# Two mixture-of-experts layers with a gated recurrent layer between them

A Trainium2 kernel in raw Bass, and a series of changes to it. Each change is traced through the code, then its result is given.

Each of the two layers normalizes `xs`, splits it into high and low float16 halves, runs a shared expert over four groups of 512 tokens and routes every token to two of eight experts through 40 slot tiles of 128 rows. For a routed tile, GpSimd gathers rows, PE transposes them and multiplies by the chosen expert's weights, DVE adds the bias, ACT applies GELU, PE multiplies back, and DVE sums the result into `y`, which is scattered to DRAM. The routed tiles run in five bodies of eight, and alternate tiles use alternate halves of `h`, `up_sum`, `hs` and the PSUM bank pairs. The routed phase reuses the shared expert's storage: `h` and `up_sum` are views of `h_sh`, and `down` writes banks 4 and 5, where the shared output was summed. Semaphores counted per tile or per group order the engines, and `link` makes an engine wait for its own earlier instruction.

## The inputs

The reference program's inputs, by name, type and shape:

~~~text
L0_attn_x: float32 [4, 512, 128]
L0_attn_gamma: float32 [128]
L0_attn_beta: float32 [128]
L0_attn_Wg: float32 [128, 128]
L0_attn_bg: float32 [128]
L0_attn_Wc: float32 [128, 128]
L0_attn_bc: float32 [128]
L0_ffn_Wfc_s: float32 [128, 512]
L0_ffn_bfc_s: float32 [512]
L0_ffn_Wproj_s: float32 [512, 128]
L0_ffn_bproj_s: float32 [128]
L0_ffn_Wr: float32 [128, 8]
L0_ffn_Wfc: float32 [8, 128, 512]
L0_ffn_bfc: float32 [8, 512]
L0_ffn_Wproj: float32 [8, 512, 128]
L0_ffn_bproj: float32 [8, 128]
~~~

## The kernel

This version passes the check below. Parts that the changes do not touch are left out, as marked.

~~~python
from contextlib import ExitStack, contextmanager
import concourse.bass as bass
from concourse import mybir
F32 = mybir.dt.float32
F16 = mybir.dt.float16
I32 = mybir.dt.int32
ALU = mybir.AluOpType
ACT = mybir.ActivationFunctionType
AX = mybir.AxisListType
ds = bass.ds
P = 128
NB, T_SEQ, C = 4, 512, 128
N = NB * T_SEQ
NT = N // P
TG = T_SEQ // P
E = 8
HID = 512
J = HID // P
U = 8
G = -(-((2 * N + E * (P - 1)) // P) // U) * U
K = 2
KN = K * N
NC = K * NT
BODIES = G // U
AHEAD = 24
EPS = 1e-5
X_SCALE = 1024.0
TOP = 2.0 ** 14
TINY = 2.0 ** -40
BIG = 1e30
LAYERS = 2
GATE_BANKS = (6, 7, 0, 1)
BIAS_BANKS = (2, 3, 6, 7)
ACT_GATES = (((1,), (0, 1), (0, 1), (0, 1)), ((1,), (1,), (1,), (1,)))
assert G % U == 0 and C == P
def macaron(nc, x_in, gamma, beta, wg, bg, wc, bc, wfc_s, bfc_s, wproj_s, bproj_s, wr, wfc, bfc, wproj, bproj, out):
    x_rows = x_in.rearrange("b (t p) c -> p (b t) c", p=P)
    out_rows = out.rearrange("b (t p) c -> p (b t) c", p=P)
    xsplit_dram = [nc.dram_tensor(f"xsplit_{i}", (N, 2 * C), F16, kind="Internal").ap() for i in range(LAYERS)]
    routed_dram = [nc.dram_tensor(f"routed_{i}", (KN + G * P, C), F32, kind="Internal").ap() for i in range(LAYERS)]
    with ExitStack() as ctx:
        def sb(name, shape, dt=F32):
            return ctx.enter_context(nc.sbuf_tensor(name, shape, dt))
        def sem(name):
            return ctx.enter_context(nc.semaphore(name))
        ps = ctx.enter_context(nc.psum_tensor("ps", [P, 8 * 512], F32))
        def bank(b, n=512):
            return ps[:, b * 512:b * 512 + n]
# ... lines 49 to 115 left out
        total = sb("total", [P, E], F16)
        tiles_i = sb("tiles_i", [P, 2, E], I32)
        tiles = sb("tiles", [P, E])
        tile_end = sb("tile_end", [P, E])
        tile_start = sb("tile_start", [P, E])
        ones8 = sb("ones8", [P, E])
        slot_of = sb("slot_of", [P, E * NT])
        slot_k = sb("slot_k", [P, K, NT * E])
        slot = sb("slot", [P, NC])
        slot_i = sb("slot_i", [P, 3, NC], I32)
        slot_g = sb("slot_g", [P, NC], F16)
        slot_p = sb("slot_p", [P, NC], F16)
        in_tile = sb("in_tile", [P, NC, G], F16)
        in_tile_id = sb("in_tile_id", [P, NC, 2, G], F16)
        held = sb("held", [P, 2, G])
        row_id = sb("row_id", [P, G])
        rt = sb("rt", [P, 5, G])
        ended = sb("ended", [P, G, E])
        gather_row = sb("gather_row", [P, G], I32)
        scatter_row = sb("scatter_row", [P, G], I32)
        tile_expert = sb("tile_expert", [P, G], I32)
        h_sh = sb("h_sh", [P, J, T_SEQ])
        hs_sh = sb("hs_sh", [P, 2, J, T_SEQ], F16)
        xg = sb("xg", [P, G * 2 * C], F16)
        in_lane = xg[:, 0:NC * P].rearrange("p (n l) -> p n l", n=NC)
        xatt = xg[:, 0:2 * N].bitcast(F32)
        routed = wraw[:, 0:K * N]
        xgT = sb("xgT", [P, 2, 2 * P], F16)
        xgT32 = xgT[:, :, :].bitcast(F32)
        h = h_sh[:, 0:2]
        hs = hs_sh[:, :, :, :].rearrange("p s j t -> p j s t")[:, 0:2]
        up_sum = h_sh[:, 2:4]
        y_low = sb("y_low", [P, 2, C])
        y = sb("y", [P, U, C])
        att = wraw[:, K * N:K * N + 5 * 2 * T_SEQ].rearrange("p (k b t) -> p k b t", k=5, b=2)
        normT, zt, at_, bt, ht = (att[:, k] for k in range(5))
# ... lines 152 to 230 left out
        SMALL = 10
        block = ctx.enter_context(nc.Block())
        class Steps:
            def __init__(self, eng, own_sem):
                self.eng, self.own_sem, self.count, self.moving = eng, own_sem, 0, 0
            def link(self, ins):
                ins.then_inc(self.own_sem, 1)
                self.count += 1
                self.eng.wait_ge(self.own_sem, self.moving + self.count)
            @contextmanager
            def loop(self, trips, links):
                start = self.count
                with self.eng.Fori(0, trips) as i:
                    self.moving = i * links
                    yield i
                self.moving = 0
                assert self.count == start + links, (self.count - start, links)
                self.count = start + trips * links
        @block.sync
        def _(sp):
# ... lines 251 to 259 left out
            sp.dma_start(w2raw[:, 0:E], wproj.rearrange("e (j p) c -> p e j c", p=P)).then_inc(routed_loaded, 16)
            sp.dma_start(b1_all[:, :], bfc.rearrange("(a e) h -> a (e h)", a=1).broadcast_to([P, E * HID])
                         ).then_inc(b1_loaded, 16)
            for layer in range(LAYERS):
                with sp.Fori(0, NB) as g:
                    sp.wait_ge(xsplit_ready, layer * NB + g + 1)
                    sp.dma_start(xsplit_dram[layer][ds(g * T_SEQ, T_SEQ), :].rearrange("(t p) c -> p t c", p=P),
                                 xsplit[:, ds(g * TG, TG)].rearrange("p t s c -> p t (s c)")).then_inc(xsplit_stored, 16)
                for k in range(U):
                    sp.wait_ge(scattered[k], 16 * BODIES * (layer + 1))
                for g in range(NB):
                    for k in range(K):
# ... lines 272 to 274 left out
                                         "(t p) c -> p t c", p=P)).then_inc(routed_back[g], 16)
            with sp.Fori(0, NB) as g:
                sp.wait_ge(x_done, g + 1)
                sp.dma_start(out_rows[:, ds(g * TG, TG), :],
                             xs[:, ds(g * T_SEQ, T_SEQ)].rearrange("p (t c) -> p t c", c=C)).then_inc(out_stored, 16)
            sp.wait_ge(out_stored, 16 * NB)
            sp.wait_ge(xsplit_stored, 16 * NB * LAYERS)
        @block.gpsimd
        def _(pool):
            steps = Steps(pool, pool_step)
            pool.memset(ident[:, :], 0.0)
            pool.memset(before[:, :], 1.0)
            pool.memset(ones16[:, :], 1.0)
            pool.memset(ones_row[:, :], 1.0)
            pool.memset(ones8[:, :], 1.0)
            pool.memset(carry[:, :], 1.0)
            pool.memset(minus_half[:, :, :], -0.5)
            pool.memset(peak[:, :], 0.0)
            pool.memset(gates[:, :, E:E + 1], 0.5)
            pool.iota(rank8[:, :], [[-1, E]], base=E, channel_multiplier=0, allow_small_or_imprecise_dtypes=True)
            pool.iota(lane[:, :], [[1, P]], base=0, channel_multiplier=0, allow_small_or_imprecise_dtypes=True)
            pool.iota(slot_tile[:, :], [[1, G]], base=0, channel_multiplier=0, allow_small_or_imprecise_dtypes=True)
            pool.iota(pair_no[:, :], [[1, NC]], base=1, channel_multiplier=0, allow_small_or_imprecise_dtypes=True)
            pool.iota(own_lane[:, :], [[0, 1]], base=0, channel_multiplier=1, allow_small_or_imprecise_dtypes=True)
            steps.link(pool.iota(spare_row[:, :], [[P, G]], base=KN + P, channel_multiplier=1,
                                 allow_small_or_imprecise_dtypes=True))
            pool.memset(carry[:, :].rearrange("p (e t) -> p e t", e=E)[:, :, 0:1], 0.0)
            pool.affine_select(out=before[:, :], in_=before[:, :], compare_op=ALU.is_gt, fill=0.0, base=0,
                               pattern=[[1, P]], channel_multiplier=-1)
            steps.link(pool.affine_select(out=ident[:, :], in_=ident[:, :], compare_op=ALU.not_equal, fill=1.0,
                                          base=0, pattern=[[-1, P]], channel_multiplier=1))
            pool.tensor_copy(ident16[:, :], ident[:, :]).then_inc(consts_made, 1)
            def ln_rstd(layer, g):
                at = slice(g * TG, (g + 1) * TG)
                pool.wait_ge(var_ready, layer * NB + g + 1)
                steps.link(pool.tensor_scalar(veps[:, at], moments[:, at, 1], EPS, X_SCALE ** -2.0, ALU.add, ALU.mult))
                pool.tensor_tensor(rstd[:, at], veps[:, at], minus_half[:, 0], ALU.pow).then_inc(rstd_ready, 1)
            def att_rstd(g):
                at = slice(g * TG, (g + 1) * TG)
                pool.wait_ge(att_var_ready, g + 1)
                pool.tensor_tensor(att_r[:, :, at], att_q[:, :, at], minus_half[:, :, :], ALU.pow
                                   ).then_inc(att_rstd_ready, 1)
            for g in range(NB):
                ln_rstd(0, g)
            for layer in range(LAYERS):
# ... lines 320 to 325 left out
                def gather(i):
                    k, n = i % U, i // U
                    if layer * BODIES + n:
                        pool.wait_ge(gathered[k], 16 * (layer * BODIES + n))
                    pool.indirect_dma_start(
                        out=xg[:, i * 2 * C:(i + 1) * 2 * C], out_offset=None, in_=xsplit_dram[layer][:, :],
                        in_offset=bass.IndirectOffsetOnAxis(ap=gather_row[:, i:i + 1], axis=0),
                    ).then_inc(gathered[k], 16)
# ... lines 334 to 345 left out
                    def add_att(b):
                        at = slice(b * T_SEQ, (b + 1) * T_SEQ)
                        pool.wait_ge(xatt_ready, b + 1)
                        pool.tensor_tensor(xs[:, at], xs[:, at], xatt[:, at], ALU.add).then_inc(x_sum_ready, 1)
# ... lines 350 to 357 left out
        def _(act):
# ... lines 359 to 368 left out
            def ln_hi(layer, g):
                act.wait_ge(ln_ready, layer * NB + g + 1)
                act.copy(xsplit[:, g * TG:(g + 1) * TG, 0, :],
                         xn[:, g * T_SEQ:(g + 1) * T_SEQ].rearrange("p (t c) -> p t c", c=C)).then_inc(ln_high, 1)
            def move_xT(layer, g):
                act.wait_ge(xT_turned, layer * NB + g + 1)
                act.copy(xT32[:, :, g * (T_SEQ // 2):(g + 1) * (T_SEQ // 2)],
                         bank(4 + g % 2).rearrange("p (s t) -> p s t", s=2)).then_inc(xT_ready, 1)
# ... lines 377 to 381 left out
            for layer in range(LAYERS):
                def sh_act(g, j):
                    act.wait_ge(sh_up, layer * NB * J + g * J + j + 1)
                    act.activation(h_sh[:, j, :], bank(j), ACT.Gelu_apprx_tanh, scale=un[:, 0:1],
                                   bias=b1T[:, E * J + j:E * J + j + 1]).then_inc(sh_gelu, 1)
                def sh_hi(g, j):
                    if j < J - layer:
                        act.wait_ge(sh_gelu, layer * NB * J + g * J + j + 1)
                        act.activation(hs_sh[:, 0, j, :], h_sh[:, j, :], ACT.Identity,
                                       scale=scale_w[:, 2:3]).then_inc(sh_high, 1)
                def high_weights(which, q):
                    e = slice(q * E // NB, (q + 1) * E // NB)
                    act.wait_ge(scales_ready, 1)
                    if which == 0:
                        act.activation(w1[:, e, 0, :], w1raw[:, e], ACT.Identity,
                                       scale=scale_w[:, 4:5]).then_inc(weights_hi, 1)
                    else:
                        act.activation(w2[:, e, :, 0, :], w2raw[:, e], ACT.Identity,
                                       scale=scale_w[:, 5:6]).then_inc(weights_hi, 1)
# ... lines 401 to 405 left out
                act.activation(gap_tanh[:, :], gap[:, :], ACT.Tanh, scale=un[:, 5:6]).then_inc(gap_tanh_ready, 1)
                sh_act(0, 3)
                sh_hi(0, 2)
                sh_hi(0, 3)
                for g in range(1, NB):
                    sh_act(g, 0)
                    for j in range(J):
                        if j + 1 < J:
                            sh_act(g, j + 1)
                        sh_hi(g, j)
                    if layer == 0 and g <= 2:
                        for q in range(NB):
                            high_weights(g - 1, q)
                def gelu(i, par):
                    act.wait_ge(sum_ready, layer * G + i + 1)
                    for half in range(2):
                        at = slice(half * HID // 2, (half + 1) * HID // 2)
                        act.activation(h[:, par, at], up_sum[:, par, at], ACT.Gelu_apprx_tanh).then_inc(gelu_ready, 1)
                def move_xg(i, par):
                    act.wait_ge(xg_turned, layer * G + i + 1)
                    act.copy(xgT32[:, par, :], bank(6 + par, P)).then_inc(xgT_ready, 1)
                def high(i, par):
                    act.wait_ge(h_slots_turned, layer * G + i + 1)
                    act.activation(hs[:, par, 0, :], bank(2 + par), ACT.Identity,
                                   scale=scale_w[:, 6:7]).then_inc(high_ready, 1)
                def move_low(i, par):
                    act.wait_ge(down_ready, layer * G + i + 1)
                    act.copy(y_low[:, par, :], bank(4 + par)[:, C:2 * C]).then_inc(y_low_ready, 1)
                move_xg(0, 0)
                move_xg(1, 1)
                gelu(0, 0)
                move_xg(2, 0)
                gelu(1, 1)
                high(0, 0)
                move_xg(3, 1)
                with act.Fori(0, BODIES - 1) as n:
                    for k in range(U):
                        high(n * U + k + 1, (k + 1) % 2)
# ... lines 444 to 459 left out
                for g in range(NB):
                    act.wait_ge(routed_back[g], 16 * K * (layer + 1))
                    for k in ACT_GATES[layer][g]:
                        for t in range(g * TG, (g + 1) * TG):
                            at = slice(k * N + t * C, k * N + (t + 1) * C)
                            ins = act.activation(routed[:, at], routed[:, at], ACT.Identity,
                                                 scale=gate_un[:, k, t:t + 1])
                    ins.then_inc(products_ready, 1)
                if layer == 0:
                    def second_norm(b):
                        act.wait_ge(xatt_ready, b + 1)
                        for t in range(b * TG, (b + 1) * TG):
                            ins = act.activation(xn[:, t * C:(t + 1) * C], xatt[:, t * C:(t + 1) * C],
                                                 ACT.Identity, scale=att_r[:, 1, t:t + 1])
                        ins.then_inc(norm_ready, 1)
                    def move_norm(b):
                        act.wait_ge(norm_turned, b + 1)
                        act.activation(normT[:, b % 2], bank(0), ACT.Identity, scale=cols[:, 0:1],
                                       bias=cols[:, 1:2]).then_inc(normT_ready, 1)
                    def gate_tanh(b):
                        act.wait_ge(gates_in, b + 1)
                        act.activation(zh[:, b % 2], bank(1), ACT.Tanh, scale=0.5,
                                       bias=half_bg[:, 0:1]).then_inc(tanh_ready, 1)
                    def gates_z(b):
                        act.wait_ge(tanh_ready, b + 1)
                        if b >= 2:
                            act.wait_ge(hT_ready, b - 1)
                        act.activation(zt[:, b % 2], zh[:, b % 2], ACT.Copy, scale=0.5, bias=0.5)
                        act.activation(at_[:, b % 2], zh[:, b % 2], ACT.Copy, scale=-0.5,
                                       bias=0.5).then_inc(z_ready, 1)
# ... lines 490 to 511 left out
        def _(dve):
# ... lines 513 to 515 left out
            def add_stats(g):
                for t in range(g * TG, (g + 1) * TG):
                    ins = dve.bn_stats(bn[:, t, :], xs[:, t * C:(t + 1) * C])
                link(ins)
                for t in range(g * TG, (g + 1) * TG):
                    ins = dve.bn_aggr(moments[:, t, :], bn[:, t, :])
                return ins
            def normalize(dst, factor, g):
                for t in range(g * TG, (g + 1) * TG):
                    ins = dve.tensor_scalar(dst[:, t * C:(t + 1) * C], xs[:, t * C:(t + 1) * C], moments[:, t, 0:1],
                                            factor[:, t:t + 1], ALU.subtract, ALU.mult)
                return ins
            def ln_norm(layer, g):
                dve.wait_ge(rstd_ready, layer * NB + g + 1)
                normalize(xn, rstd, g).then_inc(ln_ready, 1)
            def ln_low(layer, g):
                dve.wait_ge(ln_high, layer * NB + g + 1)
                dve.tensor_tensor(xsplit[:, g * TG:(g + 1) * TG, 1, :],
                                  xn[:, g * T_SEQ:(g + 1) * T_SEQ].rearrange("p (t c) -> p t c", c=C),
                                  xsplit[:, g * TG:(g + 1) * TG, 0, :], ALU.subtract).then_inc(xsplit_ready, 1)
            def spread_peaks(n, first, rnd):
                dve.wait_ge(peaksT_ready, rnd)
                link(dve.tensor_reduce(peak_max[0:n, :], bank(7)[0:n, 0:P], AX.X, ALU.max))
                dve.tensor_scalar(peak_diag[0:n, 0:n], ident[0:n, 0:n], peak_max[0:n, 0:1], None,
                                  ALU.mult).then_inc(peak_diag_ready, 1)
                dve.wait_ge(peaks_spread, rnd)
                dve.tensor_copy(peak_all[:, first:first + n], bank(7, n))
                link(dve.tensor_copy(bound[:, first:first + n], bank(7, n)))
# ... lines 544 to 575 left out
            def split_shared():
                for raw, hi, lo, col in ((w1raw[:, E], w1[:, E, 0], w1[:, E, 1], 0),
                                         (w2raw[:, E], w2[:, E, :, 0], w2[:, E, :, 1], 1)):
                    link(dve.tensor_scalar(hi, raw, scale_w[:, col:col + 1], None, ALU.mult))
                    ins = dve.scalar_tensor_tensor(lo, raw, scale_w[:, col:col + 1], hi, ALU.mult, ALU.subtract)
                ins.then_inc(weights_split, 1)
            def routed_scales():
                spread_peaks(2, 4, 2)
                scales(4, 3, 2)
                dve.memset(pick[:, 2, 0:1], 0.0).then_inc(scales_ready, 1)
# ... lines 586 to 594 left out
            def sh_lo(layer, g, j):
                if layer and j == J - 1:
                    dve.wait_ge(sh_gelu, layer * NB * J + g * J + j + 1)
                    link(dve.tensor_scalar(hs_sh[:, 0, j, :], h_sh[:, j, :], scale_w[:, 2:3], None, ALU.mult))
                else:
                    dve.wait_ge(sh_high, layer * NB * J + g * (J - layer) + j + 1)
                dve.scalar_tensor_tensor(hs_sh[:, 1, j, :], h_sh[:, j, :], scale_w[:, 2:3], hs_sh[:, 0, j, :],
                                         ALU.mult, ALU.subtract).then_inc(sh_split, 1)
            def sh_add(layer, g):
                at = slice(g * T_SEQ, (g + 1) * T_SEQ)
                dve.wait_ge(sh_down, layer * NB + g + 1)
                dve.scalar_tensor_tensor(xs[:, at], bank(4 + g % 2), un[:, 4:5], xs[:, at], ALU.mult, ALU.add)
            def low_weights(which, q):
                e = slice(q * E // NB, (q + 1) * E // NB)
                dve.wait_ge(weights_hi, which * NB + q + 1)
                if which == 0:
                    return dve.scalar_tensor_tensor(w1[:, e, 1, :], w1raw[:, e], scale_w[:, 4:5], w1[:, e, 0, :],
                                                    ALU.mult, ALU.subtract)
                return dve.scalar_tensor_tensor(w2[:, e, :, 1, :], w2raw[:, e], scale_w[:, 5:6], w2[:, e, :, 0, :],
                                                ALU.mult, ALU.subtract)
            def shared_rest(layer):
                for g in range(1, NB):
                    for j in range(J):
                        sh_lo(layer, g, j)
                        if j == 1 and layer:
                            sh_add(layer, g - 1)
                    if layer == 0 and g <= 2:
                        for q in range(NB):
                            ins = low_weights(g - 1, q)
                    if layer == 0:
                        sh_add(layer, g - 1)
                if layer == 0:
                    ins.then_inc(weights_low, 1)
            def route(layer):
                dve.wait_ge(logits_ready, NB * (layer + 1))
                link(dve.tensor_reduce(logits[:, :, :],
                                       bank(7, NT * 2 * E).rearrange("p (t s e) -> p t e s", s=2, e=E),
                                       AX.X, ALU.add))
                choose(0, logits[:, :, :])
                link(dve.scalar_tensor_tensor(logits2[:, :, :], chosen[:, 0], -BIG, logits[:, :, :], ALU.mult,
                                              ALU.add))
                choose(1, logits2[:, :, :])
                dve.tensor_tensor(gap[:, :], best[:, 1, :], best[:, 0, :], ALU.subtract).then_inc(gap_ready, 1)
                link(dve.tensor_tensor(used[:, :].rearrange("p (e t) -> p t e", e=E), chosen[:, 0], chosen[:, 1],
                                       ALU.add))
                link(dve.tensor_tensor_scan(upto[:, :], carry[:, :], used[:, :], 0.0, ALU.mult, ALU.add))
                dve.tensor_copy(total[:, :].unsqueeze(2), upto[:, :].rearrange("p (e t) -> p e t", e=E)[:, :, NT - 1:NT])
                dve.tensor_tensor(ahead[:, :], upto[:, :], used[:, :], ALU.subtract).then_inc(used_ready, 1)
                make_gates(layer)
                sh_lo(layer, 0, 0)
                dve.wait_ge(rank_ready, layer + 1)
                link(dve.tensor_scalar(tiles_i[:, 0, :], bank(6)[:, P:P + E], float(P - 1), None, ALU.add))
                link(dve.tensor_scalar(tiles_i[:, 1, :], tiles_i[:, 0, :], 7, None, ALU.logical_shift_right))
                link(dve.tensor_copy(tiles[:, :], tiles_i[:, 1, :]))
                link(dve.tensor_tensor_scan(tile_end[:, :], ones8[:, :], tiles[:, :], 0.0, ALU.mult, ALU.add))
                link(dve.tensor_tensor(tile_start[:, :], tile_end[:, :], tiles[:, :], ALU.subtract))
                link(dve.scalar_tensor_tensor(slot_of[:, :].rearrange("p (e t) -> p e t", e=E),
                                              tile_start[:, :].unsqueeze(2).broadcast_to([P, E, NT]), float(P),
                                              bank(6, P).rearrange("p (e t) -> p e t", e=E), ALU.mult, ALU.add))
                sk = [slot_k[:, k, :].rearrange("p (t e) -> p t e", e=E) for k in range(K)]
# ... lines 655 to 661 left out
                link(dve.tensor_copy(slot_i[:, 0, :], slot[:, :]))
                dve.tensor_scalar(slot_i[:, 1, :], slot_i[:, 0, :], 7, None, ALU.logical_shift_right)
                link(dve.tensor_scalar(slot_i[:, 2, :], slot_i[:, 0, :], P - 1, None, ALU.bitwise_and))
                dve.tensor_copy(slot_g[:, :], slot_i[:, 1, :])
                link(dve.tensor_copy(slot_p[:, :], slot_i[:, 2, :]))
                dve.tensor_tensor(in_tile[:, :, :], slot_tile[:, :].unsqueeze(1).broadcast_to([P, NC, G]),
                                  slot_g[:, :].unsqueeze(2).broadcast_to([P, NC, G]), ALU.is_equal
                                  ).then_inc(in_tile_ready, 1)
                sh_lo(layer, 0, 1)
                dve.wait_ge(in_tile_ready, layer + 1)
                dve.tensor_scalar(in_tile_id[:, :, 1, :], in_tile[:, :, :], own_lane[:, 0:1], None, ALU.mult
                                  ).then_inc(lane_ids_ready, 1)
                for half in range(2):
                    at = slice(half * NC // 2, (half + 1) * NC // 2)
                    dve.tensor_tensor(in_lane[:, at, :], lane[:, :].unsqueeze(1).broadcast_to([P, NC // 2, P]),
                                      slot_p[:, at].unsqueeze(2).broadcast_to([P, NC // 2, P]), ALU.is_equal
                                      ).then_inc(in_lane_ready, 1)
                    sh_lo(layer, 0, 2 + half)
                link(dve.tensor_tensor(ended[:, :, :], slot_tile[:, :].unsqueeze(2).broadcast_to([P, G, E]),
                                       tile_end[:, :].unsqueeze(1).broadcast_to([P, G, E]), ALU.is_ge))
                link(dve.tensor_reduce(rt[:, 4, :], ended[:, :, :], AX.X, ALU.add))
                dve.tensor_scalar(tile_expert[:, :], rt[:, 4, :], float(E - 1), None, ALU.min
                                  ).then_inc(experts_ready, 1)
                dve.wait_ge(held_ready, layer + 1)
                link(dve.tensor_copy(held[:, :, :].rearrange("p s g -> p (s g)"), bank(6, 2 * G)))
                link(dve.scalar_tensor_tensor(row_id[:, :], held[:, 0, :], float(P), held[:, 1, :], ALU.mult, ALU.add))
                link(dve.tensor_scalar(rt[:, 0, :], row_id[:, :], -float(P), None, ALU.add))
                dve.tensor_scalar(rt[:, 1, :], rt[:, 0, :], float(N), -float(N), ALU.is_ge, ALU.mult)
                link(dve.scalar_tensor_tensor(rt[:, 2, :], rt[:, 0, :], 0.0, spare_row[:, :], ALU.is_lt, ALU.mult))
                dve.tensor_tensor(scatter_row[:, :], rt[:, 0, :], rt[:, 2, :], ALU.add)
                link(dve.tensor_tensor(rt[:, 3, :], rt[:, 0, :], rt[:, 1, :], ALU.add))
                dve.tensor_scalar(gather_row[:, :], rt[:, 3, :], 0.0, None, ALU.max).then_inc(rows_ready, 1)
            def make_gates(layer):
                dve.wait_ge(gap_tanh_ready, layer + 1)
                dve.tensor_scalar(gate[:, 0, :], gap_tanh[:, :], -0.25, 0.25, ALU.mult, ALU.add)
                link(dve.tensor_scalar(gate[:, 1, :], gap_tanh[:, :], 0.25, 0.25, ALU.mult, ALU.add))
                for k in range(K):
                    ins = dve.tensor_tensor(gates_k[:, k], chosen[:, k],
                                            gate[:, k, :].unsqueeze(2).broadcast_to([P, NT, E]), ALU.mult)
                link(ins)
                dve.tensor_tensor(gates[:, :, 0:E], gates_k[:, 0], gates_k[:, 1], ALU.add).then_inc(gates_ready, 1)
            def routed_tiles(layer):
                def add_b1(i, par, e):
                    dve.wait_ge(up_ready, layer * G + i + 1)
                    dve.scalar_tensor_tensor(up_sum[:, par, :], bank(par), un[:, 2:3], b1_all[:, ds(e * HID, HID)],
                                             ALU.mult, ALU.add).then_inc(sum_ready, 1)
                def expert_regs(first, n):
                    dve.load(regs[0:n], tile_expert[0:1, ds(first, n)])
                    return [dve.snap(r, min_val=0, max_val=E - 1) for r in regs[0:n]]
                def low(i, par):
                    dve.wait_ge(high_ready, layer * G + i + 1)
                    dve.scalar_tensor_tensor(hs[:, par, 1, :], bank(2 + par), scale_w[:, 6:7], hs[:, par, 0, :],
                                             ALU.mult, ALU.subtract).then_inc(split_ready, 1)
                def sum_y(i, k, sent):
                    if sent is not None:
                        dve.wait_ge(scattered[k], 16 * sent)
                    dve.wait_ge(y_low_ready, layer * G + i + 1)
                    dve.tensor_tensor(y[:, k, :], bank(4 + k % 2, C), y_low[:, k % 2, :], ALU.add).then_inc(y_ready, 1)
                def body(n, sent):
                    last = isinstance(n, int) and n == BODIES - 1
                    e = expert_regs(n * U + 2, U - 2 if last else U)
                    for k in range(U):
                        i = n * U + k
                        if not last or k + 2 < U:
                            add_b1(i + 2, k % 2, e[k])
                        if k:
                            sum_y(i - 1, k - 1, sent)
                        if not last or k + 1 < U:
                            low(i + 1, (k + 1) % 2)
                    sum_y(n * U + U - 1, U - 1, sent)
                if layer == 0:
                    dve.wait_ge(b1_loaded, 16)
                e = expert_regs(0, 2)
                dve.wait_ge(sh_split, NB * J * (layer + 1))
                add_b1(0, 0, e[0])
                add_b1(1, 1, e[1])
                sh_add(layer, NB - 1)
                low(0, 0)
                body(0, layer * BODIES if layer else None)
                with dve.Fori(1, BODIES - 1) as n:
                    body(n, layer * BODIES + n)
                body(BODIES - 1, layer * BODIES + BODIES - 1)
            def add_biases(layer):
                for g in range(NB):
                    at = slice(g * T_SEQ, (g + 1) * T_SEQ)
                    dve.wait_ge(bias_ready, layer * NB + g + 1)
                    ins = dve.tensor_tensor(xs[:, at], xs[:, at], bank(BIAS_BANKS[g]), ALU.add)
                link(ins)
            def combine(layer, g):
                at = slice(g * T_SEQ, (g + 1) * T_SEQ)
                dve.wait_ge(routed_back[g], 16 * K * (layer + 1))
                for k in range(K):
                    if k in ACT_GATES[layer][g]:
                        dve.wait_ge(products_ready, layer * NB + g + 1)
                        ins = dve.tensor_tensor(xs[:, at], xs[:, at], routed[:, k * N + g * T_SEQ:k * N + (g + 1) * T_SEQ],
                                                ALU.add)
                    else:
                        for t in range(g * TG, (g + 1) * TG):
                            row = slice(t * C, (t + 1) * C)
                            ins = dve.scalar_tensor_tensor(xs[:, row], routed[:, k * N + t * C:k * N + (t + 1) * C],
                                                           gate_un[:, k, t:t + 1], xs[:, row], ALU.mult, ALU.add)
# ... lines 763 to 765 left out
            def att_stats(g):
                at = slice(g * TG, (g + 1) * TG)
                link(add_stats(g))
                link(dve.tensor_scalar(att_q[:, 0, at], moments[:, at, 1], EPS, None, ALU.add))
                link(dve.reciprocal(att_v[:, 0, at], att_q[:, 0, at]))
                link(dve.tensor_tensor(att_v[:, 1, at], moments[:, at, 1], att_v[:, 0, at], ALU.mult))
                dve.tensor_scalar(att_q[:, 1, at], att_v[:, 1, at], EPS, None, ALU.add).then_inc(att_var_ready, 1)
            def gru():
                def first_norm(b):
                    dve.wait_ge(att_rstd_ready, b + 1)
                    normalize(xatt, att_r[:, 0], b).then_inc(xatt_ready, 1)
                def scan(b):
                    par = b % 2
                    dve.wait_ge(cand_in, b + 1)
                    dve.wait_ge(z_ready, b + 1)
                    if b >= 2:
                        dve.wait_ge(h_turned, b - 1)
                    link(dve.scalar_tensor_tensor(bt[:, par], bank((2, 6)[par]), cols[:, 3:4], zt[:, par],
                                                  ALU.add, ALU.mult))
                    dve.tensor_tensor_scan(ht[:, par], at_[:, par], bt[:, par], 0.0, ALU.mult,
                                           ALU.add).then_inc(hT_ready, 1)
                def add_states(b):
                    dve.wait_ge(h_turned, b + 1)
                    dve.wait_ge(x_sum_ready, b + 1)
                    link(dve.tensor_tensor(xs[:, b * T_SEQ:(b + 1) * T_SEQ], bank(3),
                                           xs[:, b * T_SEQ:(b + 1) * T_SEQ], ALU.add))
                    add_stats(b).then_inc(var_ready, 1)
                def sum_routed(b):
                    link(combine(0, b))
                    att_stats(b)
# ... lines 796 to 811 left out
            def routed_peaks():
                dve.wait_ge(routed_loaded, 32)
                dve.tensor_reduce(peak[:, 4:5], w1raw[:, 0:E].rearrange("p e h -> p (e h)"), AX.X, ALU.max,
                                  apply_absolute_value=True)
                dve.tensor_reduce(peak[:, 5:6], w2raw[:, 0:E].rearrange("p e j c -> p (e j c)"), AX.X, ALU.max,
                                  apply_absolute_value=True).then_inc(peaks_ready, 1)
# ... lines 818 to 844 left out
        def _(pe):
            def transpose_peaks(n, first, rnd):
                pe.wait_ge(peaks_ready, rnd)
                pe.transpose(bank(7)[0:n, 0:P], peak[:, first:first + n], ident[:, :]).then_inc(peaksT_ready, 1)
                pe.wait_ge(peak_diag_ready, rnd)
                pe.matmul(bank(7, n), ones_row[0:n, :], peak_diag[0:n, 0:n], start=True,
                          stop=True).then_inc(peaks_spread, 1)
            def three(out, wh, wl, xh, xl, first, last):
                pe.matmul(out, wh, xh, start=first, stop=False, skip_group_check=True)
                pe.matmul(out, wh, xl, start=False, stop=False, skip_group_check=True)
                return pe.matmul(out, wl, xh, start=False, stop=last, skip_group_check=True)
            regs = [pe.alloc_register(f"expert_{k}") for k in range(U + 3)]
            pe.wait_ge(consts_made, 1)
            def prepare_weights():
                transpose_peaks(4, 0, 1)
                pe.wait_ge(small_loaded, 16 * (SMALL + 1))
                pe.transpose(bank(0, (E + 1) * J), b1rows[:, :], ident[0:(E + 1) * J, 0:(E + 1) * J])
                pe.transpose(bank(1)[:, 0:C], w_att_raw[:, 0], ident[:, :])
                pe.transpose(bank(1)[:, C:2 * C], w_att_raw[:, 1], ident[:, :]).then_inc(att_w_turned, 1)
# ... lines 864 to 872 left out
            def router(layer, g):
                pe.wait_ge(xT_ready, layer * NB + g + 1)
                for t in range(g * TG, (g + 1) * TG):
                    at = slice(t * 2 * E, (t + 1) * 2 * E)
                    pe.matmul(bank(7)[:, at], xT[:, 0, t * P:(t + 1) * P], wr16[:, :, :].rearrange("p s e -> p (s e)"),
                              start=True, stop=False)
# ... lines 879 to 887 left out
            for layer in range(LAYERS):
                def sh_first(g, j):
                    three(bank(j), w1[:, E, 0, j * P:(j + 1) * P], w1[:, E, 1, j * P:(j + 1) * P],
                          xT[:, 0, g * T_SEQ:(g + 1) * T_SEQ], xT[:, 1, g * T_SEQ:(g + 1) * T_SEQ], True, True
                          ).then_inc(sh_up, 1)
                def sh_second(g, j):
                    pe.wait_ge(sh_split, layer * NB * J + g * J + j + 1)
                    for t in range(TG):
                        hh, hl = (hs_sh[:, s, j, t * P:(t + 1) * P] for s in range(2))
                        ins = three(bank(4 + g % 2)[:, t * C:(t + 1) * C], hh, hl, w2[:, E, j, 0], w2[:, E, j, 1],
                                    j == 0 and t == 0, j == J - 1)
                    if j == J - 1:
                        ins.then_inc(sh_down, 1)
                def held_pairs():
# ... lines 902 to 908 left out
                    ins.then_inc(held_ready, 1)
                def turn(i, k, sent):
                    pe.wait_ge(gathered[k % U], 16 * (layer * BODIES + sent))
                    for s in range(2):
                        ins = pe.transpose(bank(6 + k % 2, P).bitcast(F16)[:, s * P:(s + 1) * P],
                                           xg[:, ds(i * 2 * C + s * C, C)], ident16[:, :])
                    ins.then_inc(xg_turned, 1)
                def up(i, par, e):
                    pe.wait_ge(xgT_ready, layer * G + i + 1)
                    wh, wl = (w1f[:, ds(e * (2 * HID) + s * HID, HID)] for s in range(2))
                    xh, xl = xgT[:, par, 0:P], xgT[:, par, P:2 * P]
                    pe.matmul(bank(par), xh, wh, start=True, stop=False)
                    pe.matmul(bank(par), xl, wh, start=False, stop=False)
                    pe.matmul(bank(par), xh, wl, start=False, stop=True).then_inc(up_ready, 1)
                def turn_h(i, par):
                    for j in range(J):
                        if j % (J // 2) == 0:
                            pe.wait_ge(gelu_ready, 2 * (layer * G) + 2 * i + 1 + j // (J // 2))
                        ins = pe.transpose(bank(2 + par)[:, j * P:(j + 1) * P], h[:, par, j * P:(j + 1) * P],
                                           ident[:, :])
                    ins.then_inc(h_slots_turned, 1)
                def down(i, par, e):
                    pe.wait_ge(split_ready, layer * G + i + 1)
                    for j in range(J):
                        hh, hl = (hs[:, par, s, j * P:(j + 1) * P] for s in range(2))
                        at = e * (2 * HID) + j * 2 * C
                        pe.matmul(bank(4 + par, 2 * C), hh, w2f[:, ds(at, 2 * C)], start=(j == 0), stop=False,
                                  skip_group_check=True)
                        ins = pe.matmul(bank(4 + par, C), hl, w2f[:, ds(at, C)], start=False, stop=(j == J - 1),
                                        skip_group_check=True)
                    ins.then_inc(down_ready, 1)
                def expert_regs(first, n, regs):
                    pe.load(regs[0:n], tile_expert[0:1, ds(first, n)])
                    return [pe.snap(r, min_val=0, max_val=E - 1) for r in regs[0:n]]
                if layer == 0:
                    pe.wait_ge(weights_split, 1)
# ... lines 945 to 950 left out
                for g in range(NB - 1):
                    if layer == 0 and g == 1:
                        transpose_peaks(2, 4, 2)
                    for j in range(J):
                        if g == 0 and j == 2:
                            held_pairs()
                        sh_second(g, j)
# ... lines 958 to 961 left out
                if layer == 0:
                    pe.wait_ge(weights_low, 1)
                e = expert_regs(0, 3, regs)
                turn(0, 0, 1)
                turn(1, 1, 1)
# ... lines 967 to 1006 left out
                    def turn_norm(b):
                        pe.wait_ge(norm_ready, b + 1)
                        for t in range(TG):
                            ins = pe.transpose(bank(0)[:, t * P:(t + 1) * P],
                                               xn[:, b * T_SEQ + t * C:b * T_SEQ + (t + 1) * C], ident[:, :])
                        ins.then_inc(norm_turned, 1)
# ... lines 1013 to 1021 left out
                    def turn_states(b):
                        pe.wait_ge(hT_ready, b + 1)
                        if b:
                            pe.wait_ge(var_ready, NB + b)
                        for t in range(TG):
                            ins = pe.transpose(bank(3)[:, t * P:(t + 1) * P], ht[:, b % 2, t * P:(t + 1) * P],
                                               ident[:, :])
                        ins.then_inc(h_turned, 1)
# ... lines 1030 to 1048 left out
_INS = ["L0_attn_x", "L0_attn_gamma", "L0_attn_beta", "L0_attn_Wg", "L0_attn_bg", "L0_attn_Wc", "L0_attn_bc",
        "L0_ffn_Wfc_s", "L0_ffn_bfc_s", "L0_ffn_Wproj_s", "L0_ffn_bproj_s", "L0_ffn_Wr", "L0_ffn_Wfc", "L0_ffn_bfc",
        "L0_ffn_Wproj", "L0_ffn_bproj"]
def kernel(**inputs):
# ... lines 1053 to 1057 left out
    for name in _INS:
        a = np.ascontiguousarray(inputs[name])
        arrays[f"in_{name}"] = a
        args.append(nc.dram_tensor(f"in_{name}", a.shape, mybir.dt.from_np(a.dtype), kind="ExternalInput").ap())
    out = nc.dram_tensor("out_x", (NB, T_SEQ, C), F32, kind="ExternalOutput").ap()
# ... lines 1063 to 1066 left out
~~~

## The check

Each version is built for the chip and then run in the instruction-level simulator with its race detector on. The run must end, and the outputs must be finite and agree with the reference within bounds. A version can fail by a data race (a PSUM bank conflict among them), a semaphore race, a deadlock, NaN or inf, wrong values, a read of memory that it has not written, or a refusal by the build. The simulator fills memory that was never written with NaN and refuses most reads of bytes that still belong to an earlier tile.

## Change 1, to the kernel above

~~~diff
--- before.py
+++ after.py
@@ -418,9 +418,7 @@
                             high_weights(g - 1, q)
                 def gelu(i, par):
                     act.wait_ge(sum_ready, layer * G + i + 1)
-                    for half in range(2):
-                        at = slice(half * HID // 2, (half + 1) * HID // 2)
-                        act.activation(h[:, par, at], up_sum[:, par, at], ACT.Gelu_apprx_tanh).then_inc(gelu_ready, 1)
+                    act.activation(h[:, par, :], up_sum[:, par, :], ACT.Gelu_apprx_tanh).then_inc(gelu_ready, 1)
                 def move_xg(i, par):
                     act.wait_ge(xg_turned, layer * G + i + 1)
                     act.copy(xgT32[:, par, :], bank(6 + par, P)).then_inc(xgT_ready, 1)
@@ -625,6 +623,7 @@
                         sh_add(layer, g - 1)
                 if layer == 0:
                     ins.then_inc(weights_low, 1)
+                sh_add(layer, NB - 1)
             def route(layer):
                 dve.wait_ge(logits_ready, NB * (layer + 1))
                 link(dve.tensor_reduce(logits[:, :, :],
@@ -724,18 +723,14 @@
                         i = n * U + k
                         if not last or k + 2 < U:
                             add_b1(i + 2, k % 2, e[k])
-                        if k:
-                            sum_y(i - 1, k - 1, sent)
                         if not last or k + 1 < U:
                             low(i + 1, (k + 1) % 2)
-                    sum_y(n * U + U - 1, U - 1, sent)
+                        sum_y(i, k, sent)
                 if layer == 0:
                     dve.wait_ge(b1_loaded, 16)
                 e = expert_regs(0, 2)
-                dve.wait_ge(sh_split, NB * J * (layer + 1))
                 add_b1(0, 0, e[0])
                 add_b1(1, 1, e[1])
-                sh_add(layer, NB - 1)
                 low(0, 0)
                 body(0, layer * BODIES if layer else None)
                 with dve.Fori(1, BODIES - 1) as n:
@@ -921,9 +916,8 @@
                     pe.matmul(bank(par), xl, wh, start=False, stop=False)
                     pe.matmul(bank(par), xh, wl, start=False, stop=True).then_inc(up_ready, 1)
                 def turn_h(i, par):
+                    pe.wait_ge(gelu_ready, layer * G + i + 1)
                     for j in range(J):
-                        if j % (J // 2) == 0:
-                            pe.wait_ge(gelu_ready, 2 * (layer * G) + 2 * i + 1 + j // (J // 2))
                         ins = pe.transpose(bank(2 + par)[:, j * P:(j + 1) * P], h[:, par, j * P:(j + 1) * P],
                                            ident[:, :])
                     ins.then_inc(h_slots_turned, 1)
~~~

The change issues each routed GELU as one activation with one `gelu_ready` increment, runs `sum_y` in its own tile's iteration, and moves the last `sh_add` into `shared_rest`, dropping the `sh_split` wait. Two things are to be checked: whether every `sh_lo` read of `h_sh` finishes before `add_b1` overwrites `up_sum`, and whether `sum_y(i, k)` can complete without anything DVE issues after it.

`up_sum` is `h_sh[:, 2:4]`. A layer makes 16 `sh_lo` calls, four in `route` and twelve in `shared_rest`; each reads one `h_sh[:, j, :]` and raises `sh_split` once. `sh_add(layer, NB - 1)` waits for `sh_down` at `layer * 4 + 4`, raised by the last matmul of `sh_second(3, 3)`, which follows PE's wait for `sh_split` at `layer * 16 + 16`. Both `add_b1` calls stand behind that `sh_down` wait on the DVE queue, so all 16 reads have finished before `up_sum` is written.

`sum_y(i, k, sent)` waits for `scattered[k]` from an earlier body and for `y_low_ready` from `move_low(i)`. Behind that lie `down(i)` and `low(i)`, which DVE issued one iteration earlier, or before `body(0, ...)` for tile 0; behind `low(i)` lie `high(i)`, `turn_h(i)`, `gelu(i)` and `add_b1(i)`. `gelu_ready` rises once per tile, matching `layer * G + i + 1`, after one activation over all 512 columns. The kernel above already sums tile `n * U + 7` before `add_b1` of the tile three later, so there the ACT and PE queues deliver `y_low` without that call. ACT's loop over `k` treats the other tiles alike; PE's loop is among the lines left out.

Verdict: it passes the check.

Result: the version passed the check.

## Change 2, to the kernel above

~~~diff
--- before.py
+++ after.py
@@ -724,11 +724,9 @@
                         i = n * U + k
                         if not last or k + 2 < U:
                             add_b1(i + 2, k % 2, e[k])
-                        if k:
-                            sum_y(i - 1, k - 1, sent)
                         if not last or k + 1 < U:
                             low(i + 1, (k + 1) % 2)
-                    sum_y(n * U + U - 1, U - 1, sent)
+                        sum_y(i, k, sent)
                 if layer == 0:
                     dve.wait_ge(b1_loaded, 16)
                 e = expert_regs(0, 2)
~~~

The change moves the first seven `sum_y` calls of a `body` from the following iteration to the end of their own tile's iteration, after `low(i + 1, ...)`, and draws the eighth into the loop without changing its order. Two things are to be checked: whether `y_low_ready` for tile `i` can arrive without the later `add_b1(i + 3, ...)`, and whether `sum_y` still runs once per tile with the `y` slot, bank and `scattered` count that belong to it.

`y_low_ready` for tile `i` is raised by `move_low(i)`, which waits for `down_ready` at `layer * G + i + 1`. `down(i)` waits for `split_ready` at the same count, raised by `low(i)`, which DVE issued one iteration earlier, or before `body(0, ...)` for tile 0. Behind `low(i)` lie `high(i)`, `turn_h(i)`, `gelu(i)` and `add_b1(i)`. As to queue order, the kernel above already runs `sum_y(n * U + U - 1, U - 1, sent)` ahead of the next body's `add_b1` for tile `n * U + U + 2`, three later. There the ACT and PE queues therefore deliver `y_low` without `add_b1(i + 3, ...)`. ACT's loop over `k` treats the other tiles alike; PE's loop is among the lines left out.

The old body called `sum_y(i - 1, k - 1, sent)` for `k` from 1 to 7 and closed with slot 7. The new one calls `sum_y(i, k, sent)` for `k` from 0 to 7. Both give the same eight triples, and 5 bodies of 8 make `G` = 40 tiles. `U` is even, so `k % 2` still names the tile's bank and `y_low` half. The call passes only `add_b1(i + 3, ...)`, which uses bank 0 or 1 and `up_sum`, neither touched by `sum_y`.

Verdict: it passes the check.

Result: the version passed the check.

## Change 3, to the kernel above

~~~diff
--- before.py
+++ after.py
@@ -133,7 +133,7 @@
         ended = sb("ended", [P, G, E])
         gather_row = sb("gather_row", [P, G], I32)
         scatter_row = sb("scatter_row", [P, G], I32)
-        tile_expert = sb("tile_expert", [P, G], I32)
+        tile_expert = sb("tile_expert", [P, G + U], I32)
         h_sh = sb("h_sh", [P, J, T_SEQ])
         hs_sh = sb("hs_sh", [P, 2, J, T_SEQ], F16)
         xg = sb("xg", [P, G * 2 * C], F16)
@@ -287,6 +287,7 @@
             pool.memset(ones16[:, :], 1.0)
             pool.memset(ones_row[:, :], 1.0)
             pool.memset(ones8[:, :], 1.0)
+            pool.memset(tile_expert[:, G:], 0)
             pool.memset(carry[:, :], 1.0)
             pool.memset(minus_half[:, :, :], -0.5)
             pool.memset(peak[:, :], 0.0)
@@ -680,7 +681,7 @@
                 link(dve.tensor_tensor(ended[:, :, :], slot_tile[:, :].unsqueeze(2).broadcast_to([P, G, E]),
                                        tile_end[:, :].unsqueeze(1).broadcast_to([P, G, E]), ALU.is_ge))
                 link(dve.tensor_reduce(rt[:, 4, :], ended[:, :, :], AX.X, ALU.add))
-                dve.tensor_scalar(tile_expert[:, :], rt[:, 4, :], float(E - 1), None, ALU.min
+                dve.tensor_scalar(tile_expert[:, 0:G], rt[:, 4, :], float(E - 1), None, ALU.min
                                   ).then_inc(experts_ready, 1)
                 dve.wait_ge(held_ready, layer + 1)
                 link(dve.tensor_copy(held[:, :, :].rearrange("p s g -> p (s g)"), bank(6, 2 * G)))
@@ -717,30 +718,32 @@
                         dve.wait_ge(scattered[k], 16 * sent)
                     dve.wait_ge(y_low_ready, layer * G + i + 1)
                     dve.tensor_tensor(y[:, k, :], bank(4 + k % 2, C), y_low[:, k % 2, :], ALU.add).then_inc(y_ready, 1)
-                def body(n, sent):
+                def body(n, e, sent):
                     last = isinstance(n, int) and n == BODIES - 1
-                    e = expert_regs(n * U + 2, U - 2 if last else U)
                     for k in range(U):
                         i = n * U + k
                         if not last or k + 2 < U:
                             add_b1(i + 2, k % 2, e[k])
                         if k:
                             sum_y(i - 1, k - 1, sent)
+                        if k == U - 1 and not last:
+                            dve.load(regs, tile_expert[0:1, ds(n * U + U + 2, U)])
                         if not last or k + 1 < U:
                             low(i + 1, (k + 1) % 2)
                     sum_y(n * U + U - 1, U - 1, sent)
                 if layer == 0:
                     dve.wait_ge(b1_loaded, 16)
-                e = expert_regs(0, 2)
+                e = expert_regs(0, U)
                 dve.wait_ge(sh_split, NB * J * (layer + 1))
                 add_b1(0, 0, e[0])
                 add_b1(1, 1, e[1])
                 sh_add(layer, NB - 1)
                 low(0, 0)
-                body(0, layer * BODIES if layer else None)
+                dve.load(regs, tile_expert[0:1, 2:2 + U])
+                body(0, e, layer * BODIES if layer else None)
                 with dve.Fori(1, BODIES - 1) as n:
-                    body(n, layer * BODIES + n)
-                body(BODIES - 1, layer * BODIES + BODIES - 1)
+                    body(n, e, layer * BODIES + n)
+                body(BODIES - 1, e, layer * BODIES + BODIES - 1)
             def add_biases(layer):
                 for g in range(NB):
                     at = slice(g * T_SEQ, (g + 1) * T_SEQ)
~~~

The change widens `tile_expert` by `U` zeroed columns, snaps the DVE expert registers once per layer, and reloads `regs` ahead of each body instead of calling `expert_regs` there. Two things are to be checked: whether the values in `e` follow each later `dve.load` into `regs`, and whether the columns of `tile_expert` from `G` on are written and visible before DVE loads them.

`expert_regs` loads `regs` and returns `dve.snap(r, min_val=0, max_val=E - 1)` for each; a snapped value is the register as it stood at the snap. `e = expert_regs(0, U)` is now the only snap in DVE's `routed_tiles`, so `e` holds the experts of tiles 0 to 7. The later `dve.load` calls rewrite `regs` and leave `e` alone. `body` passes `e[k]` to `add_b1` for tile `n * U + k + 2`: tile 2 takes tile 0's expert, and tile 39, in body 4 at `k` = 5, takes tile 5's. PE still loads its own registers for the weights, so a tile multiplies by one expert's `w1f` and adds another's row of `b1_all`. An expert that owns none of tiles 0 to 7 in a layer never gets its own bias in that layer.

Columns 40 to 47 are zeroed by `pool.memset(tile_expert[:, G:], 0)`, ahead of the linked `iota` and `consts_made`, which PE awaits before the work DVE depends on. Body 3 loads columns 34 to 41, and the last body would use only the first six. Those columns are sound, but the biases give finite, wrong outputs.

Verdict: it gives wrong values.

Result: the version gave wrong values.

~~~text
output 0 (4, 512, 128): relative error 1.049e-01 (under 2e-2 is asked for); farthest at (1, 343, 31): 1.0391606092453003 for 0.009365618228912354
~~~
